# A change to a kernel

A Trainium2 kernel in raw Bass. Each change is traced through the code before it is run; then its result is given, and at the end why.

## The kernel

This version passes the check below. Parts that the changes do not touch are left out, as marked.

~~~python
from contextlib import ExitStack
import numpy as np
import concourse.bass as bass
from concourse import mybir
F32 = mybir.dt.float32
I32 = mybir.dt.int32
U32 = mybir.dt.uint32
BF16 = mybir.dt.bfloat16
ALU = mybir.AluOpType
ACT = mybir.ActivationFunctionType
AX = mybir.AxisListType
B, T, D, H, HD = 4, 2048, 256, 16, 16
N = B * T
NT = N // 128
E, I, G = 16, 192, 4
IH = I - 128
NE = E + 1
TOPK = 4
PARTS = 2
FIRST = (0, 32)
TILES = (32, 32)
MT = max(TILES)
NI = tuple(n * TOPK + E - 1 for n in TILES)
BIG = 1e30
EPS = 1e-5
XT, PT_, NP, XI, YG, RB, XQ, YO, OS = 3, 2, 9, 5, 3, 8, 6, 3, 3
OWN = 5
STEPS = [(c, kt) for c in range(4) for kt in range(4 * c + 4)]
W_PARTS = ((0, 3), (3, 6), (6, 9), (9, 12), (12, 15), (15, NE))
ROUTE_SLOTS = 167
LOADS = [(z, 64 * odd + row, odd, k, n) for odd in (0, 1)
         for z, row, k, n in ((0, 0, 0, 2), (0, 32, 0, 2), (1, 0, 0, 1), (1, 16, 0, 1), (1, 32, 1, 1), (1, 48, 1, 1))]
LOADS += [(z, 64 - 64 * odd + row, odd, k, 1) for odd in (0, 1) for z, row, k in ((0, 0, 2), (0, 16, 0), (1, 0, 0), (1, 16, 2))]
NL = len(LOADS)
class Arena:
    def __init__(self, nc, at, end=None):
        self.nc, self.at, self.end = nc, at, end
    def __call__(self, name, shape, dt):
        size = (int(np.prod(shape[1:])) * (2 if dt == BF16 else 4) + 31) // 32 * 32
        assert self.end is None or self.at + size <= self.end, name
        t = self.nc.alloc_sbuf_tensor_at(name, shape, dt, offset=self.at)
        self.at += size
        return t
class Sems(dict):
    def __init__(self, nc, ctx):
        self.nc, self.ctx = nc, ctx
    def __missing__(self, name):
        self[name] = self.ctx.enter_context(self.nc.semaphore(name))
        return self[name]
class Once:
    def __init__(self, eng):
        self.eng, self.seen = eng, {}
    def wait_ge(self, sem, value):
        if self.seen.get(sem.num, 0) < value:
            self.eng.wait_ge(sem, value)
            self.seen[sem.num] = value
class Order:
    def __init__(self):
        self.items, self.nth = [], {}
    def __call__(self, name, *at):
        seen = self.nth.setdefault(name, {})
        seen[at] = len(seen) + 1
        self.items.append((name, *at))
    def n(self, name, *at):
        return self.nth[name][at]
    def has(self, name, *at):
        return at in self.nth.get(name, {})
class Units:
    def __init__(self):
        self.count, self.names, self.bank, self.before = 0, [], {}, {}
        self.banks = [1, 7]
    def __call__(self, *item):
        n = len(self.banks)
        self.bank[item] = self.banks[self.count % n]
        self.before[item] = self.names[self.count - n] if self.count >= n else None
        self.names.append(item)
        self.count += 1
def max_items(g):
    for p in (0, 1):
        for t in range(16):
            for kc in range(t // 4 + 1):
                for j in (2 * p, 2 * p + 1):
                    yield ("max", g, j, t, kc)
def plan():
# ... lines 85 to 87 left out
    def unit(name, *at):
        if name in ("max", "nturn", "o_proj", "o_turn", "o_logits", "cnt"):
            u(name, *at)
        o(name, *at)
    for c in range(XT):
        o("x", c)
    o("norm", 0)
    o("mod")
    o("rows", 0)
    o("x", XT)
    o("turn", 0, 0)
    o("norm", 1)
# ... lines 100 to 103 left out
    def maximum(item):
        unit(*item)
        g, j, t, kc = item[1:]
        if (j % 2, t, kc) == (1, 15, 3):
            o("neg", g, j // 2)
            turns.append([3, ("nturn", g, j // 2)])
        else:
            for x in list(turns):
                x[0] -= 1
                if x[0] == 0:
                    turns.remove(x)
                    unit(*x[1])
# ... lines 116 to 132 left out
    def fill(c):
        nonlocal filled
        if c >= 8:
            filled += 1
            while len(early) > total - total * filled // 96:
                maximum(early.pop(0))
# ... lines 139 to 174 left out
    def tick():
        for x in list(late):
            x[0] -= 1
            if x[0] <= 0:
                late.remove(x)
                for item in x[1]:
                    o(*item)
    def project(b):
        stages = ("o_load", "o_proj", "o_x1", "o_stat", "o_h2", "o_turn", "o_logits")
        for it in range(16 + len(stages) - 1):
            for d in reversed(range(len(stages))):
                if 0 <= it - d < 16:
                    while stages[d] == "o_proj" and not o.has("pack", b, 3, (it - d) // 4):
                        yield
                    unit(stages[d], b, it - d)
                    yield
    def route(p):
        o("route0", p)
        while not o.has("o_logits", (FIRST[p] + TILES[p] - 1) // 16, 15):
            yield
        o("sge", p)
        for k in range(ROUTE_SLOTS):
            if k in (81, 82):
                unit("cnt", p, k - 81)
            o("route", p, k)
            yield
# ... lines 201 to 214 left out
    def chain(*gens):
        for f in gens:
            yield from f
    def drain(f):
        for _ in f:
            pass
    def pumped(pumps):
        for x in pumps:
            x[1] += x[2]
            while x[1] >= 1:
                x[1] -= 1
                next(x[0], None)
    pend = []
    def values(g, i):
        c, kt = STEPS[i]
        o("pv", g, i)
        if kt == 4 * c + 3:
            o("oc", g // 4, g % 4, c)
            late.append([6, [("inv", g // 4, g % 4, c)]])
            late.append([10, [("on", g // 4, g % 4, c)]])
            late.append([11, [("pack", g // 4, g % 4, c)]])
# ... lines 236 to 239 left out
    def maxima(upto):
        nonlocal done
        while done < upto:
            maximum(mu[done])
            done += 1
    def flat_turns():
        while turns:
            unit(*turns.pop(0)[1])
# ... lines 248 to 265 left out
        at = done
# ... lines 267 to 328 left out
    def shared_down():
        for b in range(B):
            for f in (0, 1):
                o("w2g", b, f)
                yield
# ... lines 334 to 336 left out
    def once(name, *at):
        while not o.has(name, *at):
            yield
# ... lines 340 to 347 left out
    for m in range(len(jobs) + 3):
# ... lines 349 to 365 left out
        if m < len(jobs):
            o("jin", m)
            if m + XQ - 1 < len(jobs):
                o("jload", m + XQ - 1)
        if 1 <= m <= len(jobs):
            o("jgate", m - 1)
# ... lines 372 to 376 left out
def program(nc, x, wqk, wv, bqk, bv, wo, ob, gw, gbias, w13, w2, cT, wmod, ropec, ropes, consts, fconst, out):
    def scratch(name, shape, dt=F32):
        return nc.dram_tensor(name, shape, dt, kind="Internal").ap()
# ... lines 380 to 388 left out
    with ExitStack() as ctx:
        s = Sems(nc, ctx)
        PB = ctx.enter_context(nc.psum_tensor("PB", [128, 8, 512], F32))
        A = Arena(nc, (int(nc.sbuf_base) + 31) // 32 * 32)
# ... lines 393 to 403 left out
        L = A("L", [128, NT, 16], F32)
# ... lines 405 to 410 left out
        FC = MT + NI[0] + 1 + 1 + 2 * E
        fc_s = A("fc_s", [128, FC], F32)
        osb = A("osb", [128, OS, 512], F32)
        d16 = A("d16", [128, 2, 16], F32)
        r16 = A("r16", [128, 2, 16], F32)
        rden = A("rden", [128, 2, 512], F32)
        xin = A("xin", [128, XI, 256], F32)
        xo = A("xo", [128, 2, 256], F32)
        h2t = A("h2t", [128, 3, 256], F32)
        lT = A("lT", [128, 2, 128], F32)
        gaB = A("gaB", [128, 256], F32)
        modB = A("modB", [128, 2, 256], F32)
        st6f = A("st6f", [128, 2, 6], F32)
        mvf = A("mvf", [128, 2, 2], F32)
        vef = A("vef", [128, 2], F32)
        rsf = A("rsf", [128, 2], F32)
        Rsg, Rsb, Rrk, Rcm, Rsa = (A(f"R{n}", [128, MT, 16], F32) for n in ("sg", "sb", "rk", "cm", "sa"))
        Rselb = A("Rselb", [128, MT, 16], BF16)
        Rwsum = A("Rwsum", [128, MT], F32)
        cnt, ntile, zidx, zpad = (A(f"R{n}", [128, 16], F32) for n in ("cnt", "ntile", "zidx", "zpad"))
        cend = A("cend", [128, 2, 16], F32)
        zidu = A("zidu", [128, PARTS, 16], U32)
        utri = A("utri", [128, 128], BF16)
        onesb = A("onesb", [128, 128], BF16)
        qo_at = A.at
        QO = A("QO", [128, 3, 4, T], BF16)
        ko_at = A.at
        KO = A("KO", [128, 3, 4, T], BF16)
        v_at = A.at
        V = A("V", [128, 2, 16, 68], F32)
        P = A("P", [128, NP, 2, 512], F32)
        ON = A("ON", [128, 2, T], F32)
        assert A.at <= int(nc.sbuf_usable_end)
        set2 = 2 * 4 * T * 2
        pools = [Arena(nc, nh_end, qo_at), Arena(nc, v_at + 16 * 68 * 4, int(nc.sbuf_usable_end))]
        one = 4 * T * 2
        late_pools = [Arena(nc, qo_at + one, qo_at + set2), Arena(nc, ko_at + one, ko_at + set2)]
        def A_(name, shape, dt, pools=pools):
            size = (int(np.prod(shape[1:])) * (2 if dt == BF16 else 4) + 31) // 32 * 32
            pool = next(p for p in [*pools, *late_pools] if p.at + size <= p.end)
            return pool(name, shape, dt)
        pt = [A_(f"pt{w}", [128, 3, 4, 512], BF16, late_pools) for w in range(PT_)]
        ta = A_("ta", [128, 2, 512], F32, late_pools)
        tb = A_("tb", [128, 2, 512], F32, late_pools)
        r = A_("r", [128, 2, 4, 512], F32)
        pe_at = next(p.at for p in pools if p.at + 16384 <= p.end)
        pe_ = A_("pe_", [128, 2, 4, 512], F32)
        wm_s = nc.alloc_sbuf_tensor_at("wm_s", [128, 2, 1536], F32, offset=pe_at)
        graw = nc.alloc_sbuf_tensor_at("graw", [4, 4, 256], F32, offset=pe_at + 12288)
        vst = A_("vst", [128, 2, 4, 4, 68], F32)
        xt = A_("xt", [128, XT, 4, 256], F32)
        xn = A_("xn", [128, 2, 4, 256], F32)
        hT = A_("hT", [128, 2, 2, 512], F32)
        rC = A_("rC", [128, T], F32)
        rS = A_("rS", [128, T], F32)
        cT_s = A_("cT_s", [128, 2, 4], F32)
        ce = A_("ce", [128, 2, 4], F32)
        cd = A_("cd", [128, 2, 4], F32)
        cr = A_("cr", [128, 2, 4], F32)
        sc = A_("sc", [128, 2, 4], F32)
        cons = A_("cons", [128, 2, 128], F32)
        gneg = A_("gneg", [4, 2, 256], F32)
        gsg = A_("gsg", [4, 2, 256], F32)
        wqk_s = A_("wqk_s", [128, 2, 512], F32)
        wv_s = A_("wv_s", [128, 2, 256], F32)
        bqk_s = A_("bqk_s", [128, 4], F32)
        bv_s = A_("bv_s", [128, 2], F32)
        bvB = A_("bvB", [128, 2, 128], F32)
        st6 = A_("st6", [128, 2, 4, 6], F32)
        mv = A_("mv", [128, 2, 4, 2], F32)
        ve = A_("ve", [128, 2, 4], F32)
        rstd = A_("rstd", [128, 2, 4], F32)
        assert ko_at - qo_at == 32 * 2 * I * 4 and NE <= 32
        W13 = nc.alloc_sbuf_tensor_at("W13", [128, 2, 32, 2 * I], F32, offset=qo_at)
        w_end = NE * 2 * I * 4
        xq3 = nc.alloc_sbuf_tensor_at("xq", [128, 3, 256], F32, offset=ko_at + w_end)
        xT = nc.alloc_sbuf_tensor_at("xT", [128, 2, 2, 128], F32, offset=ko_at + w_end + 3 * 256 * 4)
        assert w_end + 5 * 256 * 4 <= set2
        A.at = qo_at + w_end
        W2 = [A("W20", [128, NE, 256], F32)]
        GB = A("GB", [128, 4, 256], F32)
        assert A.at <= ko_at
        A.at = ko_at + w_end + 5 * 256 * 4
        W2.append(A("W21", [128, NE, 256], F32))
        assert A.at <= v_at
        A.at = v_at
        sl = A("sl", [128, 2, 256], F32)
        haT = A("haT", [128, 2, 2, 128], F32)
        yo2 = A("yo", [128, 2, 256], F32)
        ws = A("ws", [128, 2, 2, 2 * I], F32)
        yg = A("yg", [128, YG, 4, 256], F32)
        xq6 = A("xq6", [128, XQ - 3, 256], F32)
        W2S = [x[:, :, :].rearrange("p a (b c) -> p (a b) c", c=256) for x in (osb, rden)]
        yo = [yo2[:, 0], yo2[:, 1], mx[:, :, :, :].rearrange("p j t k -> p (j t k)")]
        xq = [*(xq3[:, k] for k in range(3)), *(xq6[:, k] for k in range(XQ - 3))]
        acc = A("acc", [128, MT, 256], F32)
        assert A.at <= int(nc.sbuf_usable_end)
        flat = {n: t[:, :, :].rearrange("p t e -> p (t e)") for n, t in (("sg", Rsg), ("rk", Rrk), ("sa", Rsa))}
        hs = [flat["sg"][:, 0:256], flat["sg"][:, 256:512], flat["rk"][:, 0:256]]
        zr = flat["sa"][:, 0:256]
        xch = x.rearrange("(c t p) d -> c p t d", t=4, p=128)
        def nb(step):
            c, kt = STEPS[step]
            q0 = max(c * 512, kt * 128)
            return (c + 1) * 512 - q0, q0 - c * 512
        def diag(step):
            return STEPS[step][1] >= 4 * STEPS[step][0]
        def chunk(g, i):
            return 4 * g + STEPS[i][0]
        def pbuf(g, i, p):
            return (2 * (40 * g + i) + p) % NP
        def pbuf_before(g, i, p):
            k = 2 * (40 * g + i) + p - NP
            return None if k < 0 else (k // 2 // 40, k // 2 % 40)
        def cut(g, i, p):
            return o.n("cut", g, i, p)
        n_cut = 0
        o.nth["cut"] = {}
        n_w = [0] * PT_
        w_done = {}
        n_lo = {"v": 0, "g": 0}
        lo_done = {}
        n_rows = {"w_x1": [0] * XI, "w_h2": [0] * 3, "l_xi": [0] * XI}
        rows_done = {}
        n_hs = {}
        n_y = {}
        y_last = {}
        n_out = [0] * YO
        out_done = {}
        n_xs = [0] * XI
        xs_done = {}
        hs_n = 0
        hs_slot, hs_done, s_done, s_last = {}, {}, {}, {}
        yg_n = 0
        yg_slot, yg_done = {}, {}
        n_yg = [0] * YG
        for name, *at in o.items:
            if name == "exp" and diag(at[1]):
                n_cut += 1
                o.nth["cut"][tuple(at)] = n_cut
            if name == "lo":
                c = at[0]
                n_w[c % PT_] += 12 * 16
                w_done[c] = n_w[c % PT_]
                on = "v" if c < OWN or c > 13 else "g"
                n_lo[on] += 1
                lo_done[c] = (s[f"lo_{on}"], n_lo[on])
# ... lines 558 to 596 left out
        def last_with(count, key):
            return count[key]
        freed = {}
        for item, before in u.before.items():
# ... lines 601 to 620 left out
        after = {item for item in o.items[start:] if item in u.bank}
# ... lines 622 to 624 left out
        def max_n(g, j):
            return o.n("max", g, j, 15, 3)
        pv_last = {g: o.n("pv", g, 39) for g in range(16)}
        n_logits = o.nth["o_logits"]
        def t_x1(i):
            return s[f"w_x1{i % XI}"], rows_done["w_x1", i]
        def t_h2(i):
            return s[f"w_h2{i % 3}"], rows_done["w_h2", i]
# ... lines 633 to 635 left out
        def _(sync):
# ... lines 637 to 639 left out
            def load_x(c):
                sync.dma_start(xt[:, c % XT], xch[c]).then_inc(s[f"l_x{c % XT}"], 16)
            def load_xi(b, t):
                i = 16 * b + t
                sync.dma_start(xin[:, i % XI], x[128 * i:128 * i + 128, :]).then_inc(s[f"l_xi{i % XI}"], 16)
            for name, *at in o.items:
                if name == "x":
                    (c,) = at
                    if c >= XT:
                        q.wait_ge(s["xn"], c - XT + 1)
                    load_x(c)
                    if c == 0:
# ... lines 652 to 662 left out
                elif name == "gates":
                    q.wait_ge(s["gate"], 8)
                    sync.dma_start(mod_d.rearrange("n b d -> b n d"), graw[:, :, :]).then_inc(s["w_mod"], 16)
                elif name == "vstore":
                    (c,) = at
                    q.wait_ge(s["vb"], 2 * c + 2)
                    sync.dma_start(v_d[c // 4].rearrange("g p t e -> p g t e")[:, :, 4 * (c % 4):4 * (c % 4) + 4, :],
                                   vst[:, c % 2]).then_inc(s[f"w_v{c % 2}"], 16)
                elif name == "lo":
                    (c,) = at
                    w, b, tok = c % PT_, c // 4, (c % 4) * 512
                    q.wait_ge(*lo_done[c])
                    for z in (0, 1):
                        for k in range(3):
                            for half in (0, 1):
                                sync.dma_start(parts_d[b, :, z, k, 8 * half:8 * half + 8, tok:tok + 512],
                                               pt[w][:, k, 2 * z + half, :]).then_inc(s[f"w_p{w}"], 16)
                elif name == "loadg":
                    g, part = at
                    b, h0, k3 = g // 4, 4 * (g % 4), (g + 2) % 3
                    if g == 0:
                        for c in (1, 2, 3):
                            q.wait_ge(s[f"w_p{c % PT_}"], w_done[c])
                    elif g > 2:
                        q.wait_ge(s["pv"], pv_last[g - 3])
# ... lines 688 to 699 left out
                elif name == "attend":
                    for w in range(PT_):
                        q.wait_ge(s[f"w_p{w}"], n_w[w])
                    for k in (0, 1):
                        q.wait_ge(s[f"w_v{k}"], 8 * 16)
                    q.wait_ge(s["w_mod"], 16)
                    for p in (0, 1):
# ... lines 707 to 719 left out
                elif name == "oc":
# ... lines 721 to 723 left out
                    if n >= 2:
                        q.wait_ge(s["rd"], n - 1)
                    sync.dma_start(d16[:, k, :], osb[16:113:32, n % OS, :].rearrange("p (a f) -> p a f", f=16)).then_inc(s[f"l_d{k}"], 16)
                elif name == "inv":
                    b, gi, c = at
# ... lines 729 to 737 left out
                elif name == "pack":
# ... lines 739 to 743 left out
                    for j in range(4):
                        row = 64 * (gi % 2) + 16 * j
                        sync.dma_start(ON[row:row + 16, gi // 2, 512 * c:512 * c + 512],
                                       osb[32 * j:32 * j + 16, n % OS, :]).then_inc(s[f"w_on{n % OS}"], 16)
                elif name == "o_load":
                    b, t = at
# ... lines 750 to 756 left out
                    if i >= XI:
                        q.wait_ge(s["xn2"], i - XI + 1)
                        q.wait_ge(*t_x1(i - XI))
                    load_xi(b, t)
                elif name == "o_x1":
                    b, t = at
                    i = 16 * b + t
                    q.wait_ge(s["x1"], i + 1)
                    sync.dma_start(x1_d[128 * i:128 * i + 128, :], xin[:, i % XI]).then_inc(s[f"w_x1{i % XI}"], 16)
                elif name == "o_h2":
                    b, t = at
# ... lines 768 to 788 left out
                elif name == "jload":
                    (n,) = at
                    kind, p, i = jobs[n]
                    q.wait_ge(s["pv"], pv_last[14 if n < 3 else 15])
                    if n >= XQ:
                        q.wait_ge(s["jt"], n - XQ + 1)
                    if kind == "s":
                        q.wait_ge(*t_h2(i))
                        sync.dma_start(xq[n % XQ], h2_d[128 * i:128 * i + 128, :]).then_inc(s[f"l_q{n % XQ}"], 16)
                    else:
                        for k in range(3):
                            q.wait_ge(s[f"w_s{p}{k}"], s_last[p, k])
                        sync.dma_start(xq[n % XQ], xg_d[p][128 * i:128 * i + 128, :]).then_inc(s[f"l_q{n % XQ}"], 16)
                elif name == "xload":
                    (i,) = at
                    if i >= XI:
                        q.wait_ge(s["res"], i - XI + 1)
                    else:
                        q.wait_ge(s["xn2"], NT)
                        for k in range(XI):
                            q.wait_ge(*t_x1(NT - 1 - k))
                    q.wait_ge(*t_x1(i))
                    sync.dma_start(xin[:, i % XI], x1_d[128 * i:128 * i + 128, :]).then_inc(s[f"l_x1{i % XI}"], 16)
                elif name == "jdown":
                    (n,) = at
                    kind, p, i = jobs[n]
                    if kind == "x":
                        q.wait_ge(s["yo"], o.n("jdown", n))
                        sync.dma_start(y_d[p][128 * i:128 * i + 128, :], yo[n % YO]).then_inc(y_last[n][0], 16)
                elif name == "fin":
                    (i,) = at
                    n = sum(NI) + i
                    q.wait_ge(s["yo"], n + 1)
                    sync.dma_start(out[128 * i:128 * i + 128, :], yo[n % YO]).then_inc(y_last[n][0], 16)
                elif name == "second":
                    q.wait_ge(s["pv"], pv_last[15])
# ... lines 825 to 828 left out
        def _(pe):
# ... lines 830 to 832 left out
            def expert(n):
                kind, p, i = jobs[n]
                if kind != "x":
                    return slice(E, E + 1)
                if (p, i) not in regs:
                    k = min(RB, NI[p] + 1 - i)
                    half = i // RB % 2 * RB
                    pe.load(pe_regs[half:half + k], tile_e[p][:, i:i + k])
                    for j in range(k):
                        regs[p, i + j] = pe.snap(pe_regs[half + j], min_val=0, max_val=E)
                return bass.ds(regs[p, i], 1)
            for name, *at in o.items:
# ... lines 845 to 884 left out
                elif name == "v":
                    c, i = at
                    if i % 2 == 0:
                        if 2 * c + i // 2:
                            q.wait_ge(s["vb"], 2 * c + i // 2)
                        else:
                            q.wait_ge(s["gate"], 8)
                    for f in (0, 1):
                        mm = pe.matmul(PB[:, 6, 256 * (i % 2):256 * (i % 2) + 256], hT[:, c % 2, f, 128 * i:128 * i + 128],
# ... lines 894 to 1013 left out
                elif name == "jin":
                    (n,) = at
                    k = n % 2
                    q.wait_ge(s[f"l_q{n % XQ}"], 16 * (n // XQ + 1))
                    if n >= 2:
                        q.wait_ge(s["xT"], n - 1)
# ... lines 1020 to 1040 left out
                elif name == "jdown":
# ... lines 1042 to 1047 left out
                    else:
                        for wait in done_before:
                            q.wait_ge(*wait)
                    q.wait_ge(s["p0"], 3 if kind == "x" else 3 + 2 * B)
                    for f in (0, 1):
                        w = W2[f][:, expert(n), :] if kind == "x" else W2S[f][:, i // 16, :]
# ... lines 1054 to 1056 left out
        def _(dve):
# ... lines 1058 to 1071 left out
            for lo, v, cols in ((0, 0, 0), (0, 1, 64), (64, 0, 0), (64, 1, 64)):
                half = slice(lo, lo + 64)
                dve.tensor_copy(pick[half, v, cols:cols + 64], cons[half, 0, lo:lo + 64]).then_inc(s["c_k"], 1)
                dve.tensor_copy(tri[half, v, cols:cols + 64], cons[half, 1, lo:lo + 64]).then_inc(s["c_k"], 1)
            dve.tensor_copy(tri[0:64, 0, 64:128], cons[0:64, 1, 64:128]).then_inc(s["c_k"], 1)
            step = [0]
# ... lines 1078 to 1087 left out
                def prev():
                    if step[0]:
                        q.wait_ge(s["rt"], step[0])
                def done(ins):
                    step[0] += 1
                    ins.then_inc(s["rt"], 1)
                def tt(out, a, b, op):
                    prev()
                    done(dve.tensor_tensor(out, a, b, op))
                def ts(out, a, s1, s2, op0, op1=None):
                    prev()
                    if op1 is None:
                        done(dve.tensor_scalar(out, a, s1, s2, op0))
                    else:
                        done(dve.tensor_scalar(out, a, s1, s2, op0, op1))
                def stt(out, a, scalar, b, op0, op1):
                    prev()
                    done(dve.scalar_tensor_tensor(out=out, in0=a, scalar=scalar, in1=b, op0=op0, op1=op1))
                def cp(out, a):
                    prev()
                    done(dve.tensor_copy(out, a))
                def fill(out, value):
                    prev()
                    done(dve.memset(out, value))
                def add_up(out, a):
                    prev()
                    done(dve.tensor_reduce(out, a, AX.X, ALU.add))
                def ranks(vals, rank, tmp, n):
                    for d in range(1, n):
                        tt(tmp[:, :, 0:n - d], vals[:, :, 0:n - d], vals[:, :, d:n], ALU.is_ge)
                        yield
                        tt(rank[:, :, d:n], rank[:, :, d:n], tmp[:, :, 0:n - d], ALU.add)
                        yield
                        stt(rank[:, :, 0:n - d], rank[:, :, 0:n - d], 1.0, tmp[:, :, 0:n - d], ALU.add, ALU.subtract)
                        yield
# ... lines 1123 to 1245 left out
            for name, *at in o.items:
                item = (name, *at)
                if name == "norm":
                    (c,) = at
                    z = c % 2
                    q.wait_ge(s[f"l_x{c % XT}"], 16 * (c // XT + 1))
                    for i in range(4):
                        dve.bn_stats(st6[:, z, i, :], xt[:, c % XT, i, :]).then_inc(s["ln"], 1)
                    q.wait_ge(s["ln"], 9 * c + 4)
                    for i in range(4):
# ... lines 1256 to 1273 left out
                elif name == "gates":
                    gate, two = graw[:, 0:2, :], PB[0:4, 6, :].rearrange("p (n d) -> p n d", d=256)
                    q.wait_ge(s["m_gate"], 1)
                    dve.tensor_copy(gate, PB[0:4, 1, :].rearrange("p (n d) -> p n d", d=256)).then_inc(s["gate"], 1)
                    dve.tensor_copy(graw[:, 2, :], two[:, 0, :]).then_inc(s["gate"], 1)
                    dve.tensor_scalar(graw[:, 3, :], two[:, 1, :], 1.0, None, ALU.add).then_inc(s["gate"], 1)
                    q.wait_ge(s["gate"], 1)
                    dve.tensor_scalar(gneg[:, :, :], gate, -1.0, None, ALU.mult).then_inc(s["gate"], 1)
                    dve.tensor_scalar(gsg[:, :, :], gate, 0.0, 2.0, ALU.is_ge, ALU.mult).then_inc(s["gate"], 1)
                    q.wait_ge(s["gate"], 5)
                    dve.tensor_tensor(gneg[:, :, :], gate, gneg[:, :, :], ALU.max).then_inc(s["gate"], 1)
                    q.wait_ge(s["gate"], 6)
                    dve.tensor_scalar(gneg[:, :, :], gneg[:, :, :], 0.25, None, ALU.max).then_inc(s["gate"], 1)
                    q.wait_ge(s["gate"], 7)
                    dve.scalar_tensor_tensor(out=gate, in0=gsg[:, :, :], scalar=-1.0, in1=gneg[:, :, :], op0=ALU.add,
                                             op1=ALU.mult).then_inc(s["gate"], 1)
                    q.wait_ge(s["m_bv"], 1)
                    q.wait_ge(s["l_o"], 48)
                    dve.tensor_tensor(obB[:, :], obB[:, :], PB[:, 7, 256:512], ALU.add).then_inc(s["obB"], 1)
                elif name == "rot":
                    c, z, half = at
                    tok = (c % 4) * 512
                    C, S = rC[:, tok:tok + 512], rS[:, tok:tok + 512]
# ... lines 1297 to 1308 left out
                elif name == "lo" and (at[0] < OWN or at[0] > 13):
                    (c,) = at
                    w = c % PT_
                    q.wait_ge(s["p_mid"], c + 1)
                    dve.tensor_tensor(pt[w][:, 2], pe_[:, c % 2], pt[w][:, 1], ALU.subtract).then_inc(s["lo_v"], 1)
                elif name == "max":
                    g, j, t, kc = at
# ... lines 1316 to 1324 left out
                elif name == "nturn":
# ... lines 1326 to 1331 left out
                    q.wait_ge(s["nh"], n)
                    dve.tensor_tensor(nh[:, p, 1, :], PB[0:32, bank, 0:128], nh[:, p, 0, :], ALU.subtract).then_inc(s["nl"], 1)
                elif name == "attend":
                    q.wait_ge(s["mx"], max_n(0, 3))
# ... lines 1336 to 1359 left out
                elif name == "o_stat":
# ... lines 1361 to 1363 left out
                    q.wait_ge(s["x1"], i + 1)
                    dve.bn_stats(st6f[:, k], xin[:, i % XI]).then_inc(s["ln2"], 1)
                    q.wait_ge(s["ln2"], 3 * i + 1)
                    if i >= 2:
# ... lines 1368 to 1395 left out
                elif name == "w2g":
                    b, f = at
                    q.wait_ge(s["l_gb"], 16)
                    q.wait_ge(s["l_ew2"], 16 * 6)
                    for n in range(64 - OS, 64):
                        q.wait_ge(*packed[n])
                    dve.tensor_tensor(W2S[f][:, b, :], W2[f][:, E, :], GB[:, b, :], ALU.mult).then_inc(s["p0"], 1)
                elif name == "comb":
                    p, t, j = at
                    i, k, n = FIRST[p] + t, t % YG, o.n(*item)
                    if j == 1:
                        q.wait_ge(s["c0"], o.n("first", p, t))
                    else:
                        q.wait_ge(s["cb"], n - 1)
                    dve.scalar_tensor_tensor(out=acc[:, t, :], in0=yg[:, k, j, :], scalar=wts[:, i, j:j + 1], in1=acc[:, t, :],
# ... lines 1411 to 1416 left out
                elif name == "res":
                    p, t = at
                    i = FIRST[p] + t
                    q.wait_ge(s["gm"], o.n("gated", p, t))
                    q.wait_ge(s[f"l_x1{i % XI}"], xs_done[i])
                    dve.tensor_tensor(acc[:, t, :], acc[:, t, :], xin[:, i % XI], ALU.add).then_inc(s["res"], 1)
                elif name == "jgate":
                    (n,) = at
# ... lines 1425 to 1430 left out
                elif name == "jdown" and at[0] >= NI[0]:
                    (n,) = at
                    k, bank, (kind, p, i) = n % YO, 4 + n % 2, jobs[n]
                    q.wait_ge(s["dn"], n + 1)
                    q.wait_ge(*y_last[n - YO])
                    q.wait_ge(s["yo"], NI[0])
                    if kind == "x":
                        dve.tensor_copy(yo[k], PB[:, bank, 0:256]).then_inc(s["yo"], 1)
                    else:
                        q.wait_ge(s["res"], o.n("res", p, i - FIRST[p]))
                        dve.tensor_tensor(yo[k], PB[:, bank, 0:256], acc[:, i - FIRST[p], :], ALU.add).then_inc(s["yo"], 1)
        @block.scalar
        def _(act):
            q = Once(act)
            act_regs = [act.alloc_register(f"weights{j}") for j in range(2 * RB)]
            of = {}
            q.wait_ge(s["l_mod"], 32)
            act.activation(ce[:, :, :], cT_s[:, :, :], ACT.Exp, scale=-1.0).then_inc(s["c_exp"], 1)
            for name, *at in o.items:
                item = (name, *at)
                if name == "turn":
                    c, f = at
                    b, z = c // 4, c % 2
                    q.wait_ge(s["tp"], 2 * c + f + 1)
                    q.wait_ge(s["c_m"], 2)
                    if c >= 2:
                        q.wait_ge(s["v"], 2 * c - 2)
                    act.activation(hT[:, z, f, :], PB[:, 0, :], ACT.Identity, bias=mT[:, f, b:b + 1],
                                   scale=mT[:, 2 + f, b:b + 1]).then_inc(s["hT"], 1)
                elif name == "vb":
                    c, z = at
                    q.wait_ge(s["v"], 2 * c + z + 1)
                    q.wait_ge(s["c_p"], 1)
                    if c >= 2:
                        q.wait_ge(s[f"w_v{c % 2}"], 16 * (c // 2))
                    for i in (2 * z, 2 * z + 1):
                        ins = act.activation(vst[:, c % 2, :, i, :].rearrange("p g (h d) -> p g h d", d=17)[:, :, :, 0:16],
                                             PB[:, 6, 256 * (i % 2):256 * (i % 2) + 256].rearrange("p (g h d) -> p g h d", g=4, d=16),
                                             ACT.Copy)
                    ins.then_inc(s["vb"], 1)
                elif name == "hi":
                    (c,) = at
                    w = c % PT_
                    q.wait_ge(s["rsum"], 4 * c + 4)
                    if c >= PT_:
                        q.wait_ge(s[f"w_p{w}"], w_done[c - PT_])
                    act.activation(pt[w][:, 0], r[:, c % 2], ACT.Copy).then_inc(s["p_hi"], 1)
                elif name == "lo":
                    (c,) = at
                    q.wait_ge(s["p_rest"], c + 1)
                    act.activation(pt[c % PT_][:, 1], pe_[:, c % 2], ACT.Copy).then_inc(s["p_mid"], 1)
                elif name == "attend":
                    q.wait_ge(s["rsum"], 64)
                    q.wait_ge(s["rot"], 64)
                    q.wait_ge(s["xn"], 16)
                    q.wait_ge(s["qk"], 64)
                    q.wait_ge(s["lo_v"], n_lo["v"])
                    q.wait_ge(s["lo_g"], n_lo["g"])
                    q.wait_ge(s["w_mod"], 16)
                elif name == "exp":
                    g, i, p = at
                    n, c0 = nb(i)
                    q.wait_ge(s["st"], 2 * o.n(*item))
                    before = pbuf_before(g, i, p)
                    if before is not None:
                        q.wait_ge(s["pv"], o.n("pv", *before))
                    act.activation(P[:, pbuf(g, i, p), :, 0:n], PB[:, 2 * p:2 * p + 2, 0:n], ACT.Exp, scale=0.25).then_inc(s["exp"], 1)
                elif name == "oc":
                    b, gi, c = at
                    n = 4 * (4 * b + gi) + c
                    q.wait_ge(s["pv"], o.n("pv", 4 * b + gi, STEPS.index((c, 4 * c + 3))))
                    if n >= OS:
                        q.wait_ge(*packed[n - OS])
                    act.activation(osb[:, n % OS], PB[:, 7, :], ACT.Copy).then_inc(s["oc"], 1)
                elif name == "o_turn":
                    b, t = at
                    i = 16 * b + t
                    q.wait_ge(s["o_turn"], i + 1)
                    if i:
                        q.wait_ge(s["logits"], i)
                    act.activation(lT[:, :, :], PB[:, u.bank[item], 0:256].rearrange("p (f q) -> p f q", f=2),
                                   ACT.Copy).then_inc(s["lT"], 1)
                elif name == "sge":
                    (p,) = at
                    q.wait_ge(s["L"], FIRST[p] + TILES[p])
                    if p:
                        q.wait_ge(s["w_t0"], 16)
                        q.wait_ge(s["w_z0"], 16 * E)
                        for k in range(3):
                            q.wait_ge(s[f"w_s0{k}"], s_last[0, k])
                    act.activation(Rsg[:, 0:TILES[p], :], L[:, FIRST[p]:FIRST[p] + TILES[p], :], ACT.Exp, scale=-1.0).then_inc(s["sge"], 1)
                elif name == "w2":
                    q.wait_ge(s["exp"], 1280)
                    for lo, hi in ((0, 6), (6, 12), (12, NE)):
                        for f in (0, 1):
                            act.dma_start(W2[f][0:(128, IH)[f], lo:hi], w2[128 * f:128 * f + (128, IH)[f], lo:hi]).then_inc(s["l_ew2"], 16)
                elif name == "first":
                    p, t = at
                    i, k = FIRST[p] + t, t % YG
                    q.wait_ge(s[f"l_yg{k}"], yg_done[p, t])
                    q.wait_ge(s["routed"], p + 1)
                    if p:
                        q.wait_ge(s["yo"], sum(NI) + t + 1)
                    else:
                        q.wait_ge(s["proj"], 64)
                    act.activation(acc[:, t, :], yg[:, k, 0, :], ACT.Identity, scale=wts[:, i, 0:1]).then_inc(s["c0"], 1)
                elif name == "jdown" and at[0] < NI[0]:
                    (n,) = at
                    k = n % YO
                    q.wait_ge(s["dn"], n + 1)
                    if n >= YO:
                        q.wait_ge(*y_last[n - YO])
                    else:
                        q.wait_ge(s["nm"], 32)
                    act.activation(yo[k], PB[:, 4 + n % 2, 0:256], ACT.Copy).then_inc(s["yo"], 1)
                elif name == "jw":
                    (n,) = at
# ... lines 1548 to 1550 left out
                    if n >= 2:
                        q.wait_ge(s["gu"], n - 1)
                    else:
                        q.wait_ge(s["pv"], pv_last[15])
                    if (p, i) not in of:
                        m, half = min(RB, NI[p] + 1 - i), i // RB % 2 * RB
                        act.load(act_regs[half:half + m], tile_e[p][:, i:i + m])
                        for j in range(m):
                            of[p, i + j] = act.snap(act_regs[half + j], min_val=0, max_val=E)
                    act.activation(ws[:, k], W13[:, :, bass.ds(of[p, i], 1), :].rearrange("p f o c -> p f (o c)"), ACT.Copy).then_inc(s["ws"], 1)
                elif name == "jin":
                    (n,) = at
                    k = n % 2
                    q.wait_ge(s["jt"], n + 1)
                    if n >= 2:
                        q.wait_ge(s["gu"], n - 1)
                    act.activation(xT[:, k], PB[:, k, 0:256].rearrange("p (f q) -> p f q", f=2), ACT.Copy).then_inc(s["xT"], 1)
                elif name == "jgate":
                    (n,) = at
                    k = n % 2
                    q.wait_ge(s["gu"], n + 1)
                    if n >= 2:
                        q.wait_ge(s["ha"], n - 1)
                    else:
                        q.wait_ge(s["pv"], pv_last[15])
                    act.activation(sl[:, k], PB[:, 2 + k, 0:256], ACT.Silu).then_inc(s["sl"], 1)
        @block.gpsimd
        def _(pool):
            q = Once(pool)
            pool.memset(vst[:, :, :, :, :], 1.0).then_inc(s["c_p"], 1)
            q.wait_ge(s["c_p"], 1)
            pool.memset(KO[96:98, 2, 0:4:2, :], 1.0).then_inc(s["c_p"], 1)
            pool.memset(KO[32:34, 2, 1:4:2, :], 1.0).then_inc(s["c_p"], 1)
            q.wait_ge(s["c_p"], 3)
            for name, *at in o.items:
                item = (name, *at)
                if name == "norm":
                    (c,) = at
                    z = c % 2
                    q.wait_ge(s["ln"], 9 * c + 9)
                    q.wait_ge(s["c_k"], 5)
                    pool.tensor_tensor(rstd[:, z, :], ve[:, z, :], mhalf[:, :], ALU.pow).then_inc(s["rs"], 1)
                elif name == "gates":
                    q.wait_ge(s["l_o"], 48)
                    pool.tensor_copy(bvB[:, :, :], bv_s[:, :].unsqueeze(2).broadcast_to([128, 2, 128])).then_inc(s["bvB"], 1)
                elif name == "rot":
                    c, z, half = at
                    q.wait_ge(s["rot"], 4 * c + 2 * z + half + 1)
                    if c >= 2:
                        q.wait_ge(s["p_rest"], c - 1)
                    pool.tensor_tensor(r[:, c % 2, 2 * z + half, :], ta[:, half], tb[:, half],
                                       (ALU.subtract, ALU.add)[half]).then_inc(s["rsum"], 1)
                elif name == "hi":
                    (c,) = at
                    q.wait_ge(s["p_hi"], c + 1)
                    q.wait_ge(s["rsum"], 4 * c + 4)
                    q.wait_ge(s["m_gate"], 1)
                    q.wait_ge(s["w_mod"], 16)
                    if c >= 2:
                        q.wait_ge(*lo_done[c - 2])
                    pool.tensor_tensor(pe_[:, c % 2], r[:, c % 2], pt[c % PT_][:, 0], ALU.subtract).then_inc(s["p_rest"], 1)
                elif name == "lo" and not (at[0] < OWN or at[0] > 13):
                    (c,) = at
                    w = c % PT_
                    q.wait_ge(s["p_mid"], c + 1)
                    pool.tensor_tensor(pt[w][:, 2], pe_[:, c % 2], pt[w][:, 1], ALU.subtract).then_inc(s["lo_g"], 1)
                elif name == "nturn":
                    g, p = at
                    k3 = (g + 2) % 3
                    q.wait_ge(s["nl"], o.n(*item))
                    q.wait_ge(s[f"l_g{k3}"], 16 * NL * (g // 3 + 1))
                    for j in (0, 1):
                        for k in (0, 1):
                            row = (96, 32)[j] + k
                            pool.dma_start(QO[row:row + 1, k3, 2 * p + j, :].rearrange("o (t q) -> o t q", q=128),
                                           nh[16 * j:16 * j + 16, p, k, :]).then_inc(s[f"w_nm{p}"], 16)
                elif name == "attend":
                    q.wait_ge(s["rot"], 64)
                    q.wait_ge(s["hT"], 32)
                    q.wait_ge(s["vb"], 32)
                    q.wait_ge(s["p_mid"], 16)
                    q.wait_ge(s["lo_v"], n_lo["v"])
                    q.wait_ge(s["lo_g"], n_lo["g"])
                    q.wait_ge(s["rsum"], 64)
                    q.wait_ge(s["w_mod"], 16)
                elif name == "route0" and at[0] == 0:
                    pool.memset(onesb[:, :], 1.0).then_inc(s["utri"], 1)
                    q.wait_ge(s["utri"], 1)
                    pool.affine_select(out=utri[:, :], in_=onesb[:, :], compare_op=ALU.is_gt, fill=0.0, base=0, pattern=[[1, 128]],
                                       channel_multiplier=-1).then_inc(s["utri"], 1)
                elif name == "exp" and diag(at[1]):
                    g, i, p = at
                    k = pbuf(g, i, p)
                    q.wait_ge(s["exp"], o.n(*item))
                    pool.affine_select(out=P[:, k, :, 0:128], in_=P[:, k, :, 0:128], compare_op=ALU.is_ge, fill=0.0, base=0,
                                       pattern=[[0, 2], [1, 128]], channel_multiplier=-1).then_inc(s["cut"], 1)
                elif name == "on":
                    b, gi, c = at
                    n = 4 * (4 * b + gi) + c
                    q.wait_ge(s["oc"], n + 1)
                    q.wait_ge(s[f"l_rd{n % 2}"], 64 * (n // 2 + 1))
                    pool.tensor_tensor(osb[:, n % OS], osb[:, n % OS], rden[:, n % 2], ALU.mult).then_inc(s["on"], 1)
                elif name == "o_x1":
                    b, t = at
                    i = 16 * b + t
                    q.wait_ge(s["xo"], i + 1)
                    q.wait_ge(s["l_mods"], 32 * (b + 1))
                    pool.tensor_tensor(xo[:, i % 2], xo[:, i % 2], gaB[:, :], ALU.mult).then_inc(s["xg"], 1)
                    q.wait_ge(s["xg"], i + 1)
                    q.wait_ge(s[f"l_xi{i % XI}"], rows_done["l_xi", i])
                    pool.tensor_tensor(xin[:, i % XI], xo[:, i % 2], xin[:, i % XI], ALU.add).then_inc(s["x1"], 1)
                elif name == "o_stat":
                    b, t = at
# ... lines 1664 to 1666 left out
                    if i >= 2:
                        q.wait_ge(s["xn2"], i - 1)
                    pool.tensor_tensor(rsf[:, k:k + 1], vef[:, k:k + 1], mhalf[:, 0:1], ALU.pow).then_inc(s["rs2"], 1)
                elif name == "o_h2":
                    b, t = at
                    i = 16 * b + t
                    q.wait_ge(s["xn2"], i + 1)
                    q.wait_ge(s["l_mods"], 32 * (b + 1))
                    pool.tensor_tensor(h2t[:, i % 3], h2t[:, i % 3], modB[:, 1], ALU.mult).then_inc(s["md2"], 1)
                    q.wait_ge(s["md2"], i + 1)
                    pool.tensor_tensor(h2t[:, i % 3], h2t[:, i % 3], modB[:, 0], ALU.add).then_inc(s["h2"], 1)
                elif name == "zero":
                    (p,) = at
                    q.wait_ge(s["routed"], p + 1)
                    pool.memset(zr, 0.0).then_inc(s["zr"], 1)
                elif name == "zpad":
                    p, z = at
                    q.wait_ge(s["zr"], p + 1)
                    q.wait_ge(s[f"w_t{p}"], 16)
                    pool.indirect_dma_start(xg_d[p][:, :], bass.IndirectOffsetOnAxis(zidu[:, p, z:z + 1], 0), zr,
                                            None).then_inc(s[f"w_z{p}"], 16)
                elif name == "scat":
# ... lines 1689 to 1691 left out
                    q.wait_ge(s[f"l_hs{k}"], hs_done[p, t])
                    pool.indirect_dma_start(xg_d[p][:, :], bass.IndirectOffsetOnAxis(sidu[:, i, j:j + 1], 0), hs[k],
                                            None).then_inc(s[f"w_s{p}{k}"], 16)
                elif name == "yg":
# ... lines 1696 to 1700 left out
                    if t >= YG:
                        q.wait_ge(s["cb"], o.n("comb", p, t - YG, TOPK - 1))
                    elif p:
                        q.wait_ge(s["cb"], o.n("comb", p - 1, TILES[p - 1] - 1, TOPK - 1))
# ... lines 1705 to 1707 left out
def tables():
# ... lines 1709 to 1723 left out
    return np.ascontiguousarray(np.tile(c, (16, 1))), np.ascontiguousarray(np.tile(s, (16, 1))), cons, fcon
def kernel(L0_attn_x, L0_attn_qkv_w, L0_attn_qkv_b, L0_attn_out_w, L0_attn_out_b, L0_ffn_gate_w, L0_ffn_gate_bias,
# ... lines 1726 to 1759 left out
    args = {n: nc.dram_tensor(f"in_{n}", v.shape, mybir.dt.from_np(v.dtype), kind="ExternalInput").ap()
            for n, v in arrays.items()}
    args["out"] = nc.dram_tensor("out_0", (N, D), F32, kind="ExternalOutput").ap()
# ... lines 1763 to 1766 left out
~~~

## The check

Each version is built for the chip and then run in the instruction-level simulator with its race detector on. The run must end, and the outputs must be finite and agree with the reference within bounds. A version can fail by a data race, a semaphore race, a deadlock, NaN or inf, wrong values, a read of memory that it has not written, or a refusal by the build. The simulator fills memory that was never written with NaN and refuses most reads of bytes that still belong to an earlier tile. The race detector takes semaphore waits and drains, with what follows from them, as order. Queue order serves between TensorE's matmuls and transposes, except in the row-tile case below; on another engine it does not order a compute instruction's write after an earlier compute instruction's read, whatever the distance. It also counts as data races, when nothing orders them, two engines on one PSUM bank and 32-partition quadrant, reads included; two matmuls from different row tiles of one tiling mode into one bank and quadrant; and two Pool instructions in which different Q7 cores both read or both write the same 16 partitions, the cores being counted from each operand's start partition. A wait on an engine's compute instruction covers its earlier compute instructions. Most reads of SBUF or PSUM bytes last written under another tensor's name are refused, padding included.

## Change 1, to the kernel above

~~~diff
--- before.py
+++ after.py
@@ -23,7 +23,7 @@
 NI = tuple(n * TOPK + E - 1 for n in TILES)
 BIG = 1e30
 EPS = 1e-5
-XT, PT_, NP, XI, YG, RB, XQ, YO, OS = 3, 2, 9, 5, 3, 8, 6, 3, 3
+XT, PT_, NP, XI, YG, RB, XQ, YO, OS = 3, 3, 9, 5, 3, 8, 6, 3, 3
 OWN = 5
 STEPS = [(c, kt) for c in range(4) for kt in range(4 * c + 4)]
 W_PARTS = ((0, 3), (3, 6), (6, 9), (9, 12), (12, 15), (15, NE))
@@ -449,14 +449,17 @@
             size = (int(np.prod(shape[1:])) * (2 if dt == BF16 else 4) + 31) // 32 * 32
             pool = next(p for p in [*pools, *late_pools] if p.at + size <= p.end)
             return pool(name, shape, dt)
-        pt = [A_(f"pt{w}", [128, 3, 4, 512], BF16, late_pools) for w in range(PT_)]
+        pt = [A_(f"pt{w}", [128, 3, 4, 512], BF16, late_pools if w < 2 else pools) for w in range(PT_)]
         ta = A_("ta", [128, 2, 512], F32, late_pools)
         tb = A_("tb", [128, 2, 512], F32, late_pools)
-        r = A_("r", [128, 2, 4, 512], F32)
+        r_at = next(p.at for p in pools if p.at + 8192 <= p.end)
+        r = A_("r", [128, 4, 512], F32)
         pe_at = next(p.at for p in pools if p.at + 16384 <= p.end)
         pe_ = A_("pe_", [128, 2, 4, 512], F32)
         wm_s = nc.alloc_sbuf_tensor_at("wm_s", [128, 2, 1536], F32, offset=pe_at)
         graw = nc.alloc_sbuf_tensor_at("graw", [4, 4, 256], F32, offset=pe_at + 12288)
+        gneg = nc.alloc_sbuf_tensor_at("gneg", [4, 2, 256], F32, offset=r_at)
+        gsg = nc.alloc_sbuf_tensor_at("gsg", [4, 2, 256], F32, offset=r_at + 2048)
         vst = A_("vst", [128, 2, 4, 4, 68], F32)
         xt = A_("xt", [128, XT, 4, 256], F32)
         xn = A_("xn", [128, 2, 4, 256], F32)
@@ -469,8 +472,6 @@
         cr = A_("cr", [128, 2, 4], F32)
         sc = A_("sc", [128, 2, 4], F32)
         cons = A_("cons", [128, 2, 128], F32)
-        gneg = A_("gneg", [4, 2, 256], F32)
-        gsg = A_("gsg", [4, 2, 256], F32)
         wqk_s = A_("wqk_s", [128, 2, 512], F32)
         wv_s = A_("wv_s", [128, 2, 256], F32)
         bqk_s = A_("bqk_s", [128, 4], F32)
@@ -1474,12 +1475,14 @@
                     q.wait_ge(s["rsum"], 4 * c + 4)
                     if c >= PT_:
                         q.wait_ge(s[f"w_p{w}"], w_done[c - PT_])
-                    act.activation(pt[w][:, 0], r[:, c % 2], ACT.Copy).then_inc(s["p_hi"], 1)
+                    act.activation(pt[w][:, 0], r[:, :, :], ACT.Copy).then_inc(s["p_hi"], 1)
                 elif name == "lo":
                     (c,) = at
                     q.wait_ge(s["p_rest"], c + 1)
                     act.activation(pt[c % PT_][:, 1], pe_[:, c % 2], ACT.Copy).then_inc(s["p_mid"], 1)
                 elif name == "attend":
+                    for k in (0, 1):
+                        q.wait_ge(s[f"w_v{k}"], 8 * 16)
                     q.wait_ge(s["rsum"], 64)
                     q.wait_ge(s["rot"], 64)
                     q.wait_ge(s["xn"], 16)
@@ -1501,6 +1504,9 @@
                     q.wait_ge(s["pv"], o.n("pv", 4 * b + gi, STEPS.index((c, 4 * c + 3))))
                     if n >= OS:
                         q.wait_ge(*packed[n - OS])
+                    else:
+                        for w in range(PT_):
+                            q.wait_ge(s[f"w_p{w}"], n_w[w])
                     act.activation(osb[:, n % OS], PB[:, 7, :], ACT.Copy).then_inc(s["oc"], 1)
                 elif name == "o_turn":
                     b, t = at
@@ -1596,9 +1602,11 @@
                 elif name == "rot":
                     c, z, half = at
                     q.wait_ge(s["rot"], 4 * c + 2 * z + half + 1)
-                    if c >= 2:
-                        q.wait_ge(s["p_rest"], c - 1)
-                    pool.tensor_tensor(r[:, c % 2, 2 * z + half, :], ta[:, half], tb[:, half],
+                    if c:
+                        q.wait_ge(s["p_rest"], c)
+                    else:
+                        q.wait_ge(s["gate"], 8)
+                    pool.tensor_tensor(r[:, 2 * z + half, :], ta[:, half], tb[:, half],
                                        (ALU.subtract, ALU.add)[half]).then_inc(s["rsum"], 1)
                 elif name == "hi":
                     (c,) = at
@@ -1608,7 +1616,7 @@
                     q.wait_ge(s["w_mod"], 16)
                     if c >= 2:
                         q.wait_ge(*lo_done[c - 2])
-                    pool.tensor_tensor(pe_[:, c % 2], r[:, c % 2], pt[c % PT_][:, 0], ALU.subtract).then_inc(s["p_rest"], 1)
+                    pool.tensor_tensor(pe_[:, c % 2], r[:, :, :], pt[c % PT_][:, 0], ALU.subtract).then_inc(s["p_rest"], 1)
                 elif name == "lo" and not (at[0] < OWN or at[0] > 13):
                     (c,) = at
                     w = c % PT_
~~~

### Trace

1. Hunks, in order.
 - `PT_` goes 2 → 3: a third `pt` tensor and semaphore `w_p2`, with a changed length of `n_w` and changed indices of `n_w` and `w_done`.
 - Allocation: `pt2` comes from `pools`. `r` shrinks from [128,2,4,512] to [128,4,512]. `gneg` and `gsg` move to `r_at` and `r_at + 2048`.
 - ACT `hi` reads the single `r`. ACT `attend` waits `w_v0` and `w_v1` ≥ 128. ACT `oc` with n < 3 waits every `w_p`.
 - Pool `rot` waits `p_rest` ≥ c, or `gate` ≥ 8 for c = 0, and writes the single `r`. Pool `hi` reads it.

2. Space. `pt` is 3·4·512·2 = 12288 bytes, and `ta` and `tb` are 4096 each. The late pools hold 16384 each: `pt0` + `ta` and `pt1` + `tb` fill both exactly. In the ordinary pools `pt2` adds 12288, `r` gives back 8192, and `gneg` and `gsg` give back 4096: net zero. Only packing can change. `nh_end` and lines 405 to 410 are left out, so the size of pool 0 cannot be formed, and no refusal follows.

3. Does `r_at` really equal the address of `r`? It is taken after `pt2` by the same test, `p.at + 8192 <= p.end`, over the same pools, and `r` is the next allocation. `gneg` and `gsg` take 2048 bytes each, inside `r`. `pe_at` is still found after `r`, and `wm_s` (12288) plus `graw` (4096) fill the 16384 of `pe_`.

4. Can Pool's first write to `r` meet DVE still using `gneg` or `gsg`? The gate increments are three copies or adds (1 to 3 with `gate` first, then `graw` 2 and 3), `gneg` 4, `gsg` 5, the max 6, the clamp 7 and the final product 8. The last reader of both is increment 8, and Pool `rot` 0 waits `gate` ≥ 8. Later rots follow on the same Pool stream. Each of the four rots writes 512 columns, so every byte of `r` carries the name `r` before `hi` reads it after `rsum` ≥ 4c + 4.

5. Does the new gate wait form a cycle? DVE's `gates` needs `m_gate` and its own counts; its eighth increment precedes the waits for `m_bv` and `l_o`. A cycle would require DVE to have `rot` items blocked on `rsum` ahead of `gates`. The place of `gates` in `plan` is left out. Printed PE `v` for c = 0 already waits `gate` ≥ 8, and Pool `hi` 0 already waits `w_mod`, which follows `gate` 8, so the gate chain already stands near the start of chunk 0. No printed line puts `gates` late.

6. Single `r`, chunk by chunk.
 - c = 0: the rots write, `rsum` = 4, ACT `hi` 0 reads and raises `p_hi` to 1, and Pool `hi` 0 reads and raises `p_rest` to 1.
 - c = 1: `rot` waits `p_rest` ≥ 1. That covers Pool's read directly, and ACT's read because Pool `hi` 0 waited `p_hi` ≥ 1.
 - c = 7: it waits `p_rest` ≥ 7, which is `hi` 6 complete.
 - c = 15: it waits 15, which is `hi` 14. Reads before overwrites are closed for two engines, the eight Q7 cores included, since this is a semaphore wait.

7. Could that wait hang? Pool must meet `hi` c − 1 before `rot` c in `o.items`; the old bound only needed `hi` c − 2. The plan lines 139 to 174 are left out, so the order is not visible. ACT's `hi` c − 1 needs `rsum` 4c, already produced, and a `w_p` value from chunk c − 4, so no added data cycle appears. Only the unseen item order can make one.

8. Three `pt` slots. ACT `hi` 3 waits `w_p0` ≥ `w_done[0]` = 192; `hi` 8 waits `w_p2` ≥ `w_done[5]` = 384; `hi` 15 waits `w_p0` ≥ `w_done[12]` = 960. Slot 0 serves 0, 3, 6, 9, 12, 15, ending at 1152; slots 1 and 2 end at 960. The writes to `pt[w][:, 1]` and `pt[w][:, 2]` follow through `p_mid`, behind that ACT wait. A following chunk's DMAs cannot start until the preceding value is full, so the partial-increment hazard of the Trainium skill's DMA page (two DMAs in flight sharing a semaphore) does not produce an early pass.

9. Does `loadg` for g = 0 miss chunk 0? It waits for c = 1, 2, 3, now `w_p1` ≥ 192, `w_p2` ≥ 192 and `w_p0` ≥ 384. The last includes chunk 0's 192. `attend` on sync loops over all three semaphores with `n_w`.

10. `pe_` still alternates by c % 2. Pool `hi` c waits `lo_done[c - 2]`, and the `lo` subtraction is its last reader, after ACT's `p_mid`. A third `pt` slot does not alter that.

11. Bytes now under `pt2`. It lies at the start of a pool, under tensors of the attention stage, with `osb` likely among them. ACT's first three `oc` writes wait `w_p0` ≥ 1152, `w_p1` ≥ 960 and `w_p2` ≥ 960, so the stores have finished reading. `d16`, `rden` and `xin` are filled by sync after its `attend`, where the same waits stand. `L` comes from logits, behind `pack` and hence `oc`. Full `w_p` counts also imply `lo`, `p_mid`, `p_rest` and thus the last reads of `r` and `pe_`.

12. `vst` moved, perhaps under `V[:, 1]` and `P`. Its last readers are the `vstore` DMAs. Chunks 0 to 15 give eight stores per slot, 8·16 = 128, the value ACT waits for before `exp` writes `P`. Sync waits the same before its attend loads. The Pool mask on `P` follows `exp`. ACT's attend waits on `xn`, `rot` and `qk` cover shifted `xn`, `xt`, `rC`, `rS` and `wqk_s`; ACT's own `turn` and `vb` waits cover the `v` matmuls that read `hT` and `wv_s`.

13. New waits and progress. ACT's `w_v` wait needs stores fed by `vb` items ACT has already issued. The `oc` wait needs `lo` stores, which sync must issue before its own `attend`. Neither wait depends on a later ACT instruction. Operand shapes agree: `r[:, :, :]` is [128,4,512], as are `pt[w][:, 0]` and `pe_[:, c % 2]`; all are SBUF, with no new engine for any operand.

14. Weighing: no printed line shows a fault. The riskiest new access is Pool's overwrite of the single `r`, closed by `q.wait_ge(s["p_rest"], c)`, with `q.wait_ge(s["gate"], 8)` for the aliased gate scratch. What remains is a possible hang from unseen item order, or a packing refusal from unseen sizes; neither follows from the printed code. The forecast is a pass.

Verdict before the run: it passes the check (chance of passing: 77 in 100).

### Result

The version passed the check. It also gave the right result on a Trainium2 chip.

## Why change 1 passed

A near version failed with a data race:

~~~text
RaceCondition: Single-core race (core 0)
WRITE(osb_66) without proper synchronization with prior op READ(pt2_102) that updates w_p2 to 848, but this WRITE only waited on w_p2 >= 768. The prior op is SDMA packets on HWDGE queue of SP (qSPDynamicHW) engines 0,1,2,3,4,5,6,7,8,9,10,11,12,13,14,15 (#257 on engine 0).
Prior Instruction I-455 :  SP DMACopy out=[dt.bfloat16@qk_parts_set+9503744:[[196608, 16], [2048, 8], [1, 512]]] in=[dt.bfloat16@pt2_102_set+4096:[[6144, 128], [1, 1], [1, 512]]] queue=qSPDynamicHW mode=Copy oob_is_err=True cce_op=AluOpType.bypass single_packet=False ant_dge_precooked=False  update:S[w_p2]+=16
[cut]
~~~

From that version to this one:

~~~diff
--- before.py
+++ after.py
@@ -1505,4 +1505,7 @@
                     if n >= OS:
                         q.wait_ge(*packed[n - OS])
+                    else:
+                        for w in range(PT_):
+                            q.wait_ge(s[f"w_p{w}"], n_w[w])
                     act.activation(osb[:, n % OS], PB[:, 7, :], ACT.Copy).then_inc(s["oc"], 1)
                 elif name == "o_turn":
~~~

The easiest place to break is ACT's first write to `osb`. With `PT_` at 3, the third tensor is allocated by `late_pools if w < 2 else pools`, so `pt2` lies over bytes that `osb` takes later. `pt2`'s last readers are SP's twelve stores per chunk, and its last chunk is 14. Chunks 2, 5, 8, 11 and 14 give `n_w[2]` = 5·192 = 960.

ACT's own earlier wait, in `hi` 14, is only `w_done[11]` = 768. That is exactly the bound in the near version's message. The racing read updates `w_p2` to 848 = 768 + 5·16. It is the fifth store of chunk 14, the `k` = 2, `half` = 0 store, whose offset 4096 is element 2·2048. Sync's `attend` wait orders sync's own later work but not ACT.

The differing lines put `q.wait_ge(s[f"w_p{w}"], n_w[w])` before the first `osb` write, so all stores have landed. ACT's later `osb` writes follow behind that wait. The rule comes from the message: a compute write over a DMA's source must be ordered after that read, here by a wait that covers the prior read's semaphore update. Before the change both `pt` tensors lay in `late_pools`, away from `osb`.

The single `r` is kept by `q.wait_ge(s["p_rest"], c)`, since Pool's `hi` had already waited for ACT's read through `p_hi`.

The trace in hindsight. The forecast was right. Step 11 decided it: it placed `osb` likely under `pt2` and closed the write with `w_p2` ≥ 960, and the near run's message confirms that overlap. Step 14 ranked the `r` overwrite as the riskiest access, while the near run shows the `osb` write was the one that actually raced without its line. Steps 2, 5 and 7 rested on left-out sizes or item order. The pass settles these for the build and simulator: the tensors fit, the gate wait closes no cycle, and `rot` c waiting for `hi` c − 1 does not hang. The separate chip run gave the right result.

To carry over. When one more buffer in a rotation is placed over memory that a later stage writes, check that the later writer waits for the final DMA count of that buffer's semaphore, itself or through something issued behind such a wait; the rotation's own reuse wait stops one use short (here 768 of 960), and another engine's full wait alone does not cover this writer.
